# A change to a kernel

A Trainium2 kernel in raw Bass. Each change is traced through the code before it is run; then its result is given, and at the end why.

## The inputs

From the reference program:

~~~python
kernel_name = 'mk_pixart_resid_d4_seqx_r8_5deb8b'
~~~

The reference program's inputs, by name, type and shape:

~~~text
x: float32 [4, 512, 128]
ctx_1024: float32 [4, 77, 128]
condB_tau: float32 [4]
fside_BxS2_0: float32 [4, 77]
condB_pt: float32 [4]
_lenS2: int32 [4]
L0_xcond_Wq: float32 [128, 128]
L0_xcond_bq: float32 [128]
L0_xcond_Wk: float32 [128, 128]
L0_xcond_bk: float32 [128]
L0_xcond_Wv: float32 [128, 128]
L0_xcond_bv: float32 [128]
L0_xcond_Wo: float32 [128, 128]
L0_xcond_bo: float32 [128]
L0_ffn_router_w: float32 [128, 16]
L0_ffn_router_b: float32 [16]
L0_ffn_w1: float32 [16, 128, 256]
L0_ffn_b1: float32 [16, 256]
L0_ffn_w2: float32 [16, 256, 128]
L0_ffn_b2: float32 [16, 128]
L1_xcond_Wq: float32 [128, 128]
L1_xcond_bq: float32 [128]
L1_xcond_Wk: float32 [128, 128]
L1_xcond_bk: float32 [128]
L1_xcond_Wv: float32 [128, 128]
L1_xcond_bv: float32 [128]
L1_xcond_Wo: float32 [128, 128]
L1_xcond_bo: float32 [128]
L1_ffn_Wr: float32 [128, 8]
L1_ffn_br: float32 [8]
L1_ffn_W1: float32 [8, 128, 256]
L1_ffn_b1: float32 [8, 256]
L1_ffn_W2: float32 [8, 256, 128]
L1_ffn_b2: float32 [8, 128]
L2_xcond_W_a: float32 [128, 128]
L2_xcond_W_c: float32 [128, 256]
L2_ffn_in_proj_w: float32 [384, 128]
L2_ffn_in_proj_b: float32 [384]
L2_ffn_out_w: float32 [128, 128]
L2_ffn_out_b: float32 [128]
L2_ffn_ln1_g: float32 [128]
L2_ffn_ln1_b: float32 [128]
L2_ffn_router_w: float32 [8, 128]
L2_ffn_router_b: float32 [8]
L2_ffn_w1: float32 [8, 128, 128]
L2_ffn_b1: float32 [8, 128]
L2_ffn_w2: float32 [8, 128, 128]
L2_ffn_b2: float32 [8, 128]
L2_ffn_ln2_g: float32 [128]
L2_ffn_ln2_b: float32 [128]
L3_xcond_Wq: float32 [128, 128]
L3_xcond_bq: float32 [128]
L3_xcond_Wk: float32 [128, 128]
L3_xcond_bk: float32 [128]
L3_xcond_Wv: float32 [128, 128]
L3_xcond_bv: float32 [128]
L3_xcond_Wo: float32 [128, 128]
L3_xcond_bo: float32 [128]
L3_ffn_gate_w: float32 [16, 128]
L3_ffn_gate_bias: float32 [16]
L3_ffn_w1: float32 [16, 64, 128]
L3_ffn_w2: float32 [16, 128, 64]
L3_ffn_w3: float32 [16, 64, 128]
L3_ffn_ws1: float32 [64, 128]
L3_ffn_ws2: float32 [128, 64]
L3_ffn_ws3: float32 [64, 128]
~~~

## The kernel

This version passes the check below. Parts that the changes do not touch are left out, as marked.

~~~python
from contextlib import ExitStack
import numpy as np
import concourse.bass as bass
from concourse import mybir
from concourse.alu_op_type import AluOpType as ALU
F32 = mybir.dt.float32
BF16 = mybir.dt.bfloat16
U32 = mybir.dt.uint32
I32 = mybir.dt.int32
ACT = mybir.ActivationFunctionType
AX = mybir.AxisListType
P = 128
NB = 4
SQ = 512
TPB = SQ // P
NT = NB * TPB
SK = 77
CK = NB * SK
NH = 16
DK = P // NH
NG = 4
HPG = NH // NG
PAIRS = NH // 2
EPS = 1e-5
ATT_SCALE = float(np.float32(1.0) / np.sqrt(np.float32(DK)))
BIG = 1e30
WINDOW, DEV_POW, MASKED = 16.0, 128.0, 1e9
ATTN, MOE, LOCAL, MHA, GLU = "attn", "moe", "local", "mha", "glu"
LAYERS = [ATTN, MOE, ATTN, MOE, LOCAL, MHA, ATTN, GLU]
NL = len(LAYERS)
ATTN_NO = {0: 0, 2: 1, 6: 2}
EXPERTS = {1: 16, 3: 8, 5: 8, 7: 16}
HIDDEN_CHUNKS = {1: 2, 3: 2, 5: 1}
GLU_PAIRS = 9
ROWS = {}
ROWS_N = 0
# ... lines 37 to 41 left out
CONSTS = {}
CONSTS_N = 0
# ... lines 44 to 47 left out
COLS = {}
COLS_N = 0
# ... lines 50 to 53 left out
WIDE = ("wide0", "wide1")
SMALL = ("small0", "small1")
ACC = ("acc0", "acc1")
BANK = {"wide0": 0, "wide1": 2, "small0": 4, "small1": 5, "acc0": 6, "acc1": 7}
def num_row(h):
    return 32 * (h % 4) + 8 * ((h // 4) % 2) + 16 * (h // 8)
class Slots:
    def __init__(self, made, read):
        self.made, self.read = made, read
        self.uses = dict.fromkeys(BANK, 0)
        self.turn = {}
        self.where = {}
    def take(self, job, kind):
        turn = self.turn.get(kind, 0)
        self.turn[kind] = turn + 1
        slot = kind[turn % len(kind)]
        self.uses[slot] += 1
        self.where[job] = (slot, self.uses[slot])
        return slot
    def before(self, job):
        slot, n = self.where[job]
        return (self.read[slot], n - 1) if n > 1 else None
    def is_made(self, job):
        slot, n = self.where[job]
        return self.made[slot], n
    def is_read(self, job):
        slot, n = self.where[job]
        return self.read[slot], n
    def bank(self, job):
        return BANK[self.where[job][0]]
def build(nc, A, out):
    with ExitStack() as ctx:
        def sb(name, shape, dt=F32):
            return ctx.enter_context(nc.sbuf_tensor("s_" + name, shape, dt))
        def sem(name):
            return ctx.enter_context(nc.semaphore(name))
        PS = ctx.enter_context(nc.psum_tensor("psum_all", [P, 8, 512], F32))
        X = sb("x_resid", [P, NT, P])
        XN = sb("x_normed", [P, NT, P])
        XT = sb("x_turned", [P, NB, SQ])
# ... lines 94 to 113 left out
        QKV = arena[:, 0:6144].rearrange("p (t s c) -> p t s c", t=NB, s=TPB)
        H5 = sb("h5", [P, NT, P])
        PV5 = w1[3][:, :, :].rearrange("p e c -> p (e c)")
        LCTX = w2[3][:, :, :, :].rearrange("p e c d -> p (e c d)").rearrange("p (t j d) -> p t j d", t=NB, j=TPB)
# ... lines 118 to 128 left out
        KB = spare[:, 1078:1078 + 3 * HPG * CK // 2].bitcast(BF16).rearrange("p (j h s) -> p j h s", j=3, h=HPG)
# ... lines 130 to 136 left out
        QS = 3
# ... lines 138 to 145 left out
        ES = 3
        HS = 3
# ... lines 148 to 150 left out
        PROD = (arena[:, 6144:8192], hT[:, 0:2, :, :].rearrange("p a b c -> p (a b c)"))
        drow = hT[0:1, 0, :, :].rearrange("p a b -> p (a b)")[:, 0:3 * CK].rearrange("p (j s) -> p j s", j=3)
        dparts = hT[0:1, 1, 0, 0:3 * CK // 2].bitcast(BF16).rearrange("p (j s) -> p j s", j=3)
        LPT = T1[:, 0:2, :, :].rearrange("p a b c -> p (a b c)").bitcast(F32).rearrange("p (b c) -> p b c", b=NB)
        LS = (T2[:, 0:2, :, :].rearrange("p a b c -> p (a b c)").bitcast(F32)[:, 0:NB * TPB * SK]
              .rearrange("p (b i s) -> p b i s", b=NB, i=TPB))
        C = sb("combine", [P, NT, 16])
# ... lines 158 to 174 left out
        def const(name, n=P):
            a, b = CONSTS[name]
            return consts[0:n, a:b]
        def row(name, n=P):
            a, b = ROWS[name]
            return rows[0:n, a:b]
        def col(name, j=0):
            a = COLS[name][0] + j
            return cols[:, a:a + 1]
        slots = Slots({s: sem(f"made_{s}") for s in BANK}, {s: sem(f"read_{s}") for s in BANK})
        s_x = [sem(f"x_loaded{b}") for b in range(NB)]
        s_dl = sem("delta_loaded")
        s_kw = sem("context_and_key_weights_loaded")
        s_c = sem("consts_loaded")
        s_rows = sem("rows_loaded")
        s_pick = sem("picks_ready")
        s_ob = sem("out_bias_added")
        s_w = {k: sem(f"weights_loaded_{k}") for k in ("a", "m1", "m3", "m5", "m7", "loc")}
        s_out = sem("out_written")
        s_stat = sem("mean_var_ready")
        s_vare = sem("var_eps_ready")
        s_rstd = sem("rstd_ready")
        s_xn = sem("normed_ready")
        s_bo = sem("bo_added")
        s_pool0 = sem("pool_consts_ready")
        s_ones = sem("dve_consts_ready")
        s_delta = sem("delta_parts_ready")
        s_drow = sem("delta_rows_placed")
        s_kb = sem("k_blocks_ready")
        s_ks1 = [sem(f"ks1_placed{a}") for a in range(3)]
        s_ks = [sem(f"ks2_placed{a}") for a in range(3)]
        s_v2 = sem("v2_ready")
        s_q3 = sem("q_parts_ready")
        s_t1 = [sem(f"t1_placed{u}") for u in range(12)]
        s_t2 = [sem(f"t2_placed{u}") for u in range(12)]
        s_nmx = sem("max_ready")
        s_prod = sem("att_out_ready")
        s_lr = sem("logits_ready")
        s_le = sem("logit_exps_ready")
        s_cw = sem("combine_ready")
        s_sil = sem("silu_ready")
        s_glu = sem("glu_hidden_ready")
        s_lg = sem("gauss_arg_ready")
        s_ge = sem("gauss_ready")
        s_gc = sem("gauss_context_ready")
        s_ls = sem("local_scores_ready")
        s_lx = sem("local_exps_ready")
        s_lp = sem("local_probs_ready")
        s_p5 = sem("qk_products_ready")
        s_s5 = sem("mha_shifted_ready")
        s_e5 = sem("mha_exps_ready")
        s_c5 = sem("mha_ctx_ready")
        s_h5 = sem("h_ready")
        s_pin = sem("qkv_ready")
        s_actc = sem("act_chain")
        s_dve = [sem(f"dve_chain{i}") for i in range(NL + 1)]
        s_pv = sem("values_summed")
        s_yglu = sem("glu_summed")
        units = [(L, b) for L in range(NL) for b in range(NB)]
        attn_units = [(L, b) for L, b in units if LAYERS[L] == ATTN]
        n_attn = {u: i for i, u in enumerate(attn_units)}
        moe_units = [(L, b) for L, b in units if LAYERS[L] in (MOE, MHA, GLU)]
        n_moe = {u: i for i, u in enumerate(moe_units)}
        exp_units = [u for u in moe_units if LAYERS[u[0]] == MOE]
        n_exp = {u: i for i, u in enumerate(exp_units)}
        def steps_of(L):
            return PAIRS if LAYERS[L] == ATTN else GLU_PAIRS if LAYERS[L] == GLU else EXPERTS[L]
        def following(u):
            L, b = u
            if b < NB - 1:
                return (L, b + 1)
            return (L + 1, 0) if L + 1 < NL and LAYERS[L + 1] not in (LOCAL, MHA) else None
        def ahead(u, n):
            L, b = u
            v = (L, b + n) if b + n < NB else (L + 1, b + n - NB)
            return v if v[0] < NL and LAYERS[v[0]] == ATTN else None
        PLACES = {
            "pe": {"stats": 0, "norm": 0, "front": 1, "turn": 0, "Q": 2, "M0": 0, "M1": 1, "M2": 2, "M3": 3, "MT": 5, "R": 3, "CT": 7},
            "dve": {"stats": 6, "norm": 7, "front": 0, "turn": 0, "Q": 2, "M0": 0, "M1": 1, "M2": 2, "M3": 3, "MT": 3, "R": 3, "CT": 6},
            "act": {"stats": 0, "norm": 0, "front": 2, "turn": 1, "Q": 3, "M0": 0, "M1": 0, "M2": 0, "M3": 0, "MT": 6, "R": 3, "CT": 7},
        }
        DIVIDE_AT, OUT_AT, ADD_AT = 3, 6, 7
        def plan(u, engine):
            L, b = u
            todo = []
            v = following(u)
            if v:
                todo += [(stage, *v) for stage in (("M0", "M1", "M2", "M3", "MT") if LAYERS[v[0]] == ATTN
                                                   else ("front", "R", "CT"))]
            v = ahead(u, 2)
            if v:
                todo += [(stage, *v) for stage in ("front", "Q")]
            v = ahead(u, 3)
            if v:
                todo += [("stats", *v), ("norm", *v)]
            if L + 1 < NL and LAYERS[L + 1] == LOCAL and b:
                todo += [("front", L + 1, b - 1)]
            todo = [(PLACES[engine]["turn" if x[0] == "front" and LAYERS[x[1]] == ATTN else x[0]], *x) for x in todo]
            todo.sort(key=lambda x: x[0])
            todo = [(x[0] * steps_of(u[0]) // 8, *x[1:]) for x in todo]
            if LAYERS[L] == GLU and engine != "pe":
                todo = [(x[0] + (x[1] in ("R", "CT")), *x[1:]) for x in todo]
            return todo
        BEFORE = ([(stage, 0, 0) for stage in ("keys", "stats", "norm", "front", "Q", "values")]
                  + [(stage, 0, 1) for stage in ("stats", "norm", "front")]
                  + [(stage, 0, 0) for stage in ("M0", "M1", "M2", "M3", "MT")]
                  + [("Q", 0, 1), ("stats", 0, 2), ("norm", 0, 2)])
        norms = [("in", L, b) for stage, L, b in BEFORE if stage == "stats"]
        for L, b in units:
            if LAYERS[L] == LOCAL:
                if b == 0:
                    norms += [("in", L, NB - 1)]
                continue
            if LAYERS[L] == MHA and b == 0:
                norms += [("in", L, c) for c in range(NB)] + [("ln1", L, c) for c in range(NB)]
            norms += [("in", *v) for _, stage, *v in plan((L, b), "dve")
                      if stage == "stats" or stage == "front" and LAYERS[v[0]] != MHA and LAYERS[v[0]] != ATTN]
            if LAYERS[L] == MHA:
                norms.append(("ln2", L, b))
        n_in = {x[1:]: i + 1 for i, x in enumerate(x for x in norms if x[0] == "in")}
        def values_summed(eng, n):
            u, p = divmod(n, PAIRS)
            g = p // 2
            if g % 2:
                eng.wait_ge(*slots.is_made(("PV", *attn_units[u], g // 2)))
            else:
                eng.wait_ge(s_pv, 2 * u + g // 2 + 1)
        def glu_summed(eng, n):
            b, p = divmod(n, GLU_PAIRS)
            if p < GLU_PAIRS - 1:
                eng.wait_ge(s_yglu, (GLU_PAIRS - 1) * b + p + 1)
            else:
                eng.wait_ge(*slots.is_made(("Y", 7, b)))
        block = ctx.enter_context(nc.Block())
        @block.tensor
        def _(pe):
            def start(job, kind):
                slots.take(job, kind)
                w = slots.before(job)
                if w:
                    pe.wait_ge(*w)
                return slots.bank(job)
            def finish(job, ins):
                ins.then_inc(slots.is_made(job)[0], 1)
            def have(job):
                pe.wait_ge(*slots.is_read(job))
            def turn(job, src, ready, value):
                pe.wait_ge(ready, value)
                k = start(job, SMALL)
                for i in range(TPB):
                    mm = pe.transpose(PS[:, k, 128 * i:128 * i + 128], src[:, i, :], ident)
                finish(job, mm)
            def front(L, b):
                turn(("T", L, b), XN[:, TPB * b:TPB * b + TPB, :], s_xn, n_in[L, b])
            def keys(a):
                if a:
                    pe.wait_ge(s_w["a"], 16 * 3)
                else:
                    pe.wait_ge(s_kw, 16 * 2)
                k = start(("K", a), SMALL)
                finish(("K", a), pe.matmul(PS[:, k, 0:CK], wattn[:, a, 1, :], ctxT[:, :], start=True, stop=True))
            def values(a):
                k = start(("V", a), SMALL)
                for b in range(NB):
                    mm = pe.matmul(PS[0:SK, k, 128 * b:128 * b + 128], ctxT[:, SK * b:SK * b + SK],
                                   wattn[:, a, 2, :], start=True, stop=True)
                finish(("V", a), mm)
            def k_prep(a):
                keys(a)
                values(a)
            def project_q(L, b):
                have(("T", L, b))
                k = start(("Q", L, b), SMALL)
                finish(("Q", L, b), pe.matmul(PS[:, k, :], wattn[:, ATTN_NO[L], 0, :], XT[:, b, :],
                                              start=True, stop=True))
            def max_scores(L, b, i):
                u = n_attn[L, b]
                if i == 0:
                    pe.wait_ge(s_t1[u], 16 * 12)
                    pe.wait_ge(s_ks1[ATTN_NO[L]], 16 * 12)
                    pe.wait_ge(s_drow, 16 * 3)
                    pe.wait_ge(s_pool0, 4)
                for g in range(NG):
                    k = start(("M", L, b, i, g), SMALL)
                    o = PS[:, k, 0:HPG * SK].rearrange("p (h s) -> p h s", h=HPG)
                    finish(("M", L, b, i, g),
                           pe.matmul(o, T1[:, u % QS, g, 128 * i:128 * i + 128],
                                     KS1[:, HPG * g:HPG * g + HPG, SK * b:SK * b + SK], start=True, stop=True))
            def turn_max(L, b):
                u = n_attn[L, b]
                pe.wait_ge(s_nmx, u + 1)
                k = start(("MT", L, b), SMALL)
                for i in range(TPB):
                    mm = pe.transpose(PS[0:2 * NH, k, 128 * i:128 * i + 128], nmx2[:, u % 2, i, :], ident)
                finish(("MT", L, b), mm)
            def attn_unit(L, b, hook):
                u = n_attn[L, b]
                def scores(p):
                    k = start(("S", L, b, p), WIDE)
                    for y in range(2):
                        h = 2 * p + y
                        keys = slice(SK * b, SK * b + SK)
                        pe.matmul(PS[0:SK, k + y, :], KS1[:, h, keys], T1[:, u % QS, h // HPG, :],
                                  start=True, stop=False)
                        mm = pe.matmul(PS[0:SK, k + y, :], KS2[:, h, keys], T2[:, u % QS, h // HPG, :],
                                       start=False, stop=True)
                    finish(("S", L, b, p), mm)
                have(("MT", L, b))
                pe.wait_ge(s_t2[u], 16 * 12)
                pe.wait_ge(s_ks[ATTN_NO[L]], 16 * 12)
                pe.wait_ge(s_pick, 1)
                pe.wait_ge(s_v2, ATTN_NO[L] + 1)
                scores(0)
                scores(1)
                for p in range(PAIRS):
                    if p % 2:
                        g = p // 2
                        if g % 2 == 0:
                            k = start(("PV", L, b, g // 2), ACC)
                        have(("S", L, b, p - 1))
                        have(("S", L, b, p))
                        for j in range(HPG):
                            mm = pe.matmul(PS[32 * j:32 * j + 32, k, :], V2[:, b, HPG * g + j, :],
                                           Eexp[:, (PAIRS * u + p - 1 + j // 2) % ES, j % 2, :],
                                           start=(g % 2 == 0), stop=(g % 2 == 1))
                        if g % 2:
                            finish(("PV", L, b, g // 2), mm)
                        else:
                            mm.then_inc(s_pv, 1)
                    if p + 2 < PAIRS:
                        scores(p + 2)
                    hook(p)
            def attn_out(L, b):
                pe.wait_ge(s_prod, n_attn[L, b] + 1)
                k = start(("O", L, b), SMALL)
                for i in range(TPB):
                    mm = pe.matmul(PS[:, k, 128 * i:128 * i + 128], att[:, 5, 128 * i:128 * i + 128],
                                   wattn[:, ATTN_NO[L], 3, :], start=True, stop=True)
                finish(("O", L, b), mm)
            def route(L, b):
                have(("T2" if LAYERS[L] == MHA else "T", L, b))
                if (L, b) == (1, 0):
                    pe.wait_ge(s_w["a"], 16 * 3)
                k = start(("R", L, b), SMALL)
                for i in range(TPB):
                    mm = pe.matmul(PS[:, k, 16 * i:16 * i + EXPERTS[L]], XT[:, b, 128 * i:128 * i + 128], rw[L],
                                   start=True, stop=True)
                finish(("R", L, b), mm)
            def turn_combine(L, b):
                n = n_moe[L, b]
                pe.wait_ge(s_cw, n + 1)
                k = start(("CT", L, b), SMALL)
                for i in range(TPB):
                    if LAYERS[L] == GLU:
                        mm = pe.transpose(PS[0:64, k, 128 * i:128 * i + 128], c7[:, b % 2, i, :], ident)
                    else:
                        mm = pe.transpose(PS[0:EXPERTS[L], k, 128 * i:128 * i + 128],
                                          C[:, TPB * b + i, 0:EXPERTS[L]], ident)
                finish(("CT", L, b), mm)
            def moe_unit(L, b, hook):
                E, NC = EXPERTS[L], HIDDEN_CHUNKS[L]
                pe.wait_ge(s_w[f"m{L}"], 16 * 3)
                def hidden(e):
                    k = start(("H", L, b, e), WIDE)
                    for c in range(NC):
                        mm = pe.matmul(PS[:, k + c, :], w1[L][:, e, 128 * c:128 * c + 128], XT[:, b, :],
                                       start=True, stop=True)
                    finish(("H", L, b, e), mm)
                hidden(0)
                have(("CT", L, b))
                k = start(("B2", L, b), ACC)
                for i in range(TPB):
                    mm = pe.matmul(PS[:, k, 128 * i:128 * i + 128], cT[0:E, b % 2, 128 * i:128 * i + 128],
                                   b2[L][:, :], start=True, stop=True)
                finish(("B2", L, b), mm)
                for e in range(E):
                    if e + 1 < E:
                        hidden(e + 1)
                    k = start(("Y", L, b, e), ACC)
                    have(("H", L, b, e))
                    hs = (E * b + e) % HS
                    for i in range(TPB):
                        for c in range(NC):
                            mm = pe.matmul(PS[:, k, 128 * i:128 * i + 128],
                                           hT[:, hs, c, 128 * i:128 * i + 128],
                                           w2[L][:, e, c, :], start=(c == 0), stop=(c == NC - 1))
                    finish(("Y", L, b, e), mm)
                    hook(e)
            def glu_unit(L, b, hook):
                pe.wait_ge(s_w["m7"], 16 * 3)
                pe.wait_ge(s_pick, 2)
                def hidden(p):
                    k = start(("H", L, b, p), WIDE)
                    pe.matmul(PS[:, k, :], w1[7][:, p, :], XT[:, b, :], start=True, stop=True)
                    finish(("H", L, b, p),
                           pe.matmul(PS[:, k + 1, :], w3_7[:, p, :], XT[:, b, :], start=True, stop=True))
                    k = start(("CB", L, b, p), SMALL)
                    finish(("CB", L, b, p), pe.matmul(PS[:, k, :], pick7[:, 128 * p:128 * p + 128],
                                                      cT7[:, b % 2, :], start=True, stop=True))
                have(("CT", L, b))
                hidden(0)
                hidden(1)
                for p in range(GLU_PAIRS):
                    if p + 2 < GLU_PAIRS:
                        hidden(p + 2)
                    if p == 0:
                        k = start(("Y", L, b), ACC)
                    have(("CB", L, b, p))
                    for i in range(TPB):
                        mm = pe.matmul(PS[:, k, 128 * i:128 * i + 128], gl[:, (GLU_PAIRS * b + p) % 3, 1, 128 * i:128 * i + 128],
                                       w2[7][:, p, :], start=(p == 0 and i == 0), stop=(p == GLU_PAIRS - 1),
                                       skip_group_check=True)
                    if p == GLU_PAIRS - 1:
                        finish(("Y", L, b), mm)
                    else:
                        mm.then_inc(s_yglu, 1)
                    hook(p)
            def local_layer(L):
                pe.wait_ge(s_w["loc"], 16)
                k = start(("E4",), SMALL)
                finish(("E4",), pe.matmul(PS[:, k, 0:CK], wloc[:, 0, :], ctxT[:, :], start=True, stop=True))
                for b in range(NB):
                    if b == NB - 1:
                        front(L, b)
                    have(("T", L, b))
                    have(("E4",))
                    k = start(("LS", b), SMALL)
                    for i in range(TPB):
                        mm = pe.matmul(PS[:, k, SK * i:SK * i + SK], XT[:, b, 128 * i:128 * i + 128],
                                       Eloc[:, SK * b:SK * b + SK], start=True, stop=True)
                    finish(("LS", b), mm)
                for b in range(NB):
                    pe.wait_ge(s_lp, b + 1)
                    k = start(("LT", b), SMALL)
                    for i in range(TPB):
                        mm = pe.transpose(PS[0:SK, k, 128 * i:128 * i + 128], LS[:, b, i, :], ident)
                    finish(("LT", b), mm)
                pe.wait_ge(s_gc, 1)
                for b in range(NB):
                    have(("LT", b))
                    k = start(("LC", b), SMALL)
                    finish(("LC", b), pe.matmul(PS[:, k, :], Gc[:, b, :], LPT[0:SK, b, :],
                                                start=True, stop=True))
                for b in range(NB):
                    have(("LC", b))
                    k = start(("LO", b), SMALL)
                    for i in range(TPB):
                        o = PS[:, k, 128 * i:128 * i + 128]
                        pe.matmul(o, hT[:, b % HS, b // HS, 128 * i:128 * i + 128], wloc[:, 1, :],
                                  start=True, stop=False)
                        mm = pe.matmul(o, XT[:, b, 128 * i:128 * i + 128], wloc[:, 2, :], start=False, stop=True)
                    finish(("LO", b), mm)
            def mha_layer(L):
                for b in range(NB):
                    front(L, b)
                pe.wait_ge(s_w["m5"], 16 * 3)
                for b in range(NB):
                    have(("T", L, b))
                for i in range(TPB):
                    for b in range(NB):
                        k = start(("QKV", b, i), SMALL)
                        finish(("QKV", b, i), pe.matmul(PS[:, k, 0:3 * P], XT[:, b, 128 * i:128 * i + 128],
                                                        win5[:, 0:3 * P], start=True, stop=True))
                pe.wait_ge(s_c5, TPB)
                for b in range(NB):
                    k = start(("AT", b), SMALL)
                    for i in range(TPB):
                        mm = pe.transpose(PS[:, k, 128 * i:128 * i + 128], LCTX[:, b, i, :], ident)
                    finish(("AT", b), mm)
                    have(("AT", b))
                    k = start(("AO", b), SMALL)
                    for i in range(TPB):
                        mm = pe.matmul(PS[:, k, 128 * i:128 * i + 128],
                                       hT[:, b % HS, b // HS, 128 * i:128 * i + 128],
                                       win5[:, 3 * P:4 * P], start=True, stop=True)
                    finish(("AO", b), mm)
                    if b == NB - 2:
                        mha_front(L, 0)
                route(L, 0)
                turn_combine(L, 0)
            def mha_front(L, b):
                turn(("T2", L, b), H5[:, TPB * b:TPB * b + TPB, :], s_h5, b + 1)
            def stage_of(stage, L, b):
                if stage in ("stats", "norm"):
                    pass
                elif stage == "keys":
                    pe.wait_ge(s_c, 16 * 2)
                    keys(0)
                elif stage == "values":
                    values(0)
                elif stage == "front":
                    (mha_front if LAYERS[L] == MHA else front)(L, b)
                elif stage == "Q":
                    project_q(L, b)
                elif stage == "MT":
                    turn_max(L, b)
                elif stage == "R":
                    route(L, b)
                elif stage == "CT":
                    turn_combine(L, b)
                else:
                    max_scores(L, b, int(stage[1]))
            for x in BEFORE:
                stage_of(*x)
            for n, (L, b) in enumerate(units):
                if LAYERS[L] == LOCAL:
                    if b == 0:
                        local_layer(L)
                    continue
                if LAYERS[L] == MHA and b == 0:
                    mha_layer(L)
                todo = plan((L, b), "pe")
                prev = units[n - 1] if n and LAYERS[units[n - 1][0]] == ATTN else None
                def hook(step):
                    for at, *x in todo:
                        if at == step:
                            stage_of(*x)
                    if step == OUT_AT and prev:
                        attn_out(*prev)
                    if step == 3 and (L, b) == (1, 2):
                        k_prep(1)
                    if step == 3 and (L, b) == (3, 1):
                        k_prep(2)
                {ATTN: attn_unit, MOE: moe_unit, MHA: moe_unit, GLU: glu_unit}[LAYERS[L]](L, b, hook)
        @block.vector
        def _(dve):
# ... lines 601 to 603 left out
            def link(ins):
                j = stage[0]
                count[j] += 1
                ins.then_inc(s_dve[j], 1)
                dve.wait_ge(s_dve[j], count[j])
            def made(job):
                dve.wait_ge(*slots.is_made(job))
                return slots.bank(job)
            def read(job, ins):
                ins.then_inc(slots.is_read(job)[0], 1)
            def settled(job):
                dve.wait_ge(*slots.is_read(job))
            def norm_stats(which, L, b, src):
                n = norms.index((which, L, b))
                if n >= 1:
                    dve.wait_ge(s_stat, n)
                for i in range(TPB):
                    ins = dve.bn_stats(stats[:, i, :], src[:, i, :])
                link(ins)
                for i in range(TPB):
                    ins = dve.bn_aggr(mv[:, n % 2, i, :], stats[:, i, :])
                ins.then_inc(s_stat, 1)
            def norm_apply(which, L, b, src, dst):
                n = norms.index((which, L, b))
                dve.wait_ge(s_stat, n + 1)
                dve.wait_ge(s_rstd, n + 1)
                for i in range(TPB):
                    ins = dve.tensor_scalar(dst[:, i, :], src[:, i, :], mv[:, n % 2, i, 0:1], rstd[:, n % 2, i:i + 1],
                                            ALU.subtract, ALU.mult)
                if which == "in":
                    ins.then_inc(s_xn, 1)
                else:
                    link(ins)
            def tiles(t, b):
                return t[:, TPB * b:TPB * b + TPB, :]
            def front_stats(L, b):
                if L == 0:
                    dve.wait_ge(s_x[b], 16)
                norm_stats("in", L, b, tiles(X, b))
            def front_apply(L, b):
                norm_apply("in", L, b, tiles(X, b), tiles(XN, b))
            def front(L, b):
                front_stats(L, b)
                front_apply(L, b)
            def delta_parts():
                link(dve.tensor_scalar(drow[:, 1, :], drow[:, 0, :], ATT_SCALE, None, ALU.mult))
                link(dve.tensor_copy(dparts[:, 0, :], drow[:, 1, :]))
                link(dve.tensor_tensor(drow[:, 2, :], drow[:, 1, :], dparts[:, 0, :], ALU.subtract))
                link(dve.tensor_copy(dparts[:, 1, :], drow[:, 2, :]))
                dve.tensor_tensor(dparts[:, 2, :], drow[:, 2, :], dparts[:, 1, :], ALU.subtract).then_inc(s_delta, 1)
# ... lines 654 to 683 left out
            def k_prep(a):
                keys(a)
                values(a)
            def split_q(L, b):
                u = n_attn[L, b]
                k = made(("Q", L, b))
                if u:
                    dve.wait_ge(s_q3, u)
                else:
                    dve.wait_ge(s_rows, 16 * 4)
                    link(dve.tensor_scalar(tscale[:, :], row("tau"), ATT_SCALE, None, ALU.mult))
# ... lines 695 to 705 left out
            def max_scores(L, b, i):
                u = n_attn[L, b]
                if u >= 1 and i == 0:
                    dve.wait_ge(s_nmx, u)
                for g in range(NG):
                    job = ("M", L, b, i, g)
                    k = made(job)
                    read(job, dve.tensor_reduce(nmx[:, u % 2, i, HPG * g:HPG * g + HPG],
                                                PS[:, k, 0:HPG * SK].rearrange("p (h s) -> p h s", h=HPG),
                                                AX.X, ALU.max, negate=True))
            def max_parts(L, b):
                u = n_attn[L, b]
                settled(("M", L, b, TPB - 1, NG - 2))
                settled(("M", L, b, TPB - 1, NG - 1))
                m = nmx[:, u % 2, :, :]
                link(dve.tensor_copy(nmxh[:, :, :], m))
                dve.tensor_copy(nmx2[:, u % 2, :, 0:NH], nmxh[:, :, :])
                dve.tensor_tensor(nmx2[:, u % 2, :, NH:2 * NH], m, nmxh[:, :, :], ALU.subtract).then_inc(s_nmx, 1)
            def join_heads(L, b):
                u = n_attn[L, b]
                low, high = const("low_rows"), const("high_rows")
                jb = ("PV", L, b, 1)
                settled(("PV", L, b, 0))
                k = made(jb)
                dve.scalar_tensor_tensor(att[:, 2, :], PS[:, k, :], low, att[:, 0, :], ALU.mult, ALU.add)
                read(jb, dve.scalar_tensor_tensor(att[:, 3, :], PS[:, k, :], high, att[:, 1, :], ALU.mult, ALU.add))
            def divide_heads(L, b):
                u = n_attn[L, b]
                settled(("PV", L, b, 1))
                link(dve.reciprocal(att[:, 4, :], att[:, 2, :]))
                link(dve.stream_shuffle(att[:, 2, :], att[:, 4, :], [(i + 16) % 32 for i in range(32)]))
                dve.tensor_tensor(att[:, 5, :], att[:, 3, :], att[:, 2, :], ALU.mult).then_inc(s_prod, 1)
            def add_out(L, b):
                k = made(("O", L, b))
                dve.wait_ge(s_bo, n_attn[L, b] + 1)
                x = tiles(X, b)
                read(("O", L, b), dve.tensor_tensor(x, PS[:, k, :].rearrange("p (i d) -> p i d", i=TPB), x, ALU.add))
                settled(("O", L, b))
            def spread(ap, n):
                return ap.unsqueeze(len(ap.shape)).to_broadcast(list(ap.shape) + [n])
            def over(ap, n):
                return ap.unsqueeze(1).to_broadcast([ap.shape[0], n] + list(ap.shape[1:]))
            def top(values, n=16):
                for i in range(TPB):
                    ins = dve.max(v8[:, i, :], values[:, i, 0:n])
                link(ins)
                for i in range(TPB):
                    ins = dve.max_index(i8[:, i, :], v8[:, i, :], values[:, i, 0:n])
                link(ins)
                link(dve.tensor_copy(if8[:, :, :], i8[:, :, :]))
            def chosen(dst, K, n):
                io = const("iota16")[:, 0:n]
                for i in range(TPB):
                    ins = dve.tensor_tensor(oh[:, i, 0:K, 0:n], over(io, K), spread(if8[:, i, 0:K], n), ALU.is_equal)
                link(ins)
                for i in range(TPB):
                    ins = dve.tensor_reduce(dst[:, i, :], oh[:, i, 0:K, 0:n].rearrange("p k e -> p e k"), AX.X, ALU.add)
                link(ins)
            def logits_of(L, b):
                k = made(("R", L, b))
                E = EXPERTS[L]
                z = PS[:, k, 0:16 * TPB].rearrange("p (i e) -> p i e", i=TPB)[:, :, 0:E]
                read(("R", L, b), dve.tensor_tensor(lg[:, :, 0:E], z, over(row(f"rb{L}"), TPB), ALU.add))
                settled(("R", L, b))
                return lg[:, :, 0:E]
            def route_moe(L, b):
                E = EXPERTS[L]
# ... lines 773 to 781 left out
                mask = r16[:, 1, :, 0:E]
                chosen(mask, 4 if L == 1 else 1, E)
                yield
                dve.wait_ge(s_le, x + 1)
                ex = r16[:, 2, :, 0:E]
                em = r16[:, 3, :, 0:E]
                link(dve.tensor_tensor(em, ex, mask, ALU.mult))
                link(dve.tensor_reduce(r1[:, 0, :], em if L == 1 else ex, AX.X, ALU.add))
                link(dve.reciprocal(r1[:, 1, :], r1[:, 0, :]))
                dve.tensor_tensor(tiles(C, b)[:, :, 0:E], em, spread(r1[:, 1, :], E), ALU.mult).then_inc(s_cw, 1)
                dve.wait_ge(s_cw, n + 1)
            def route_mha(L, b):
                E = EXPERTS[L]
                n = n_moe[L, b]
                z = logits_of(L, b)
                top(z, E)
                yield
                link(dve.tensor_tensor(r1[:, 2, :], if8[:, :, 0], if8[:, :, 1], ALU.max))
                dve.tensor_tensor(tiles(C, b)[:, :, 0:E], over(const("iota16")[:, 0:E], TPB), spread(r1[:, 2, :], E),
                                  ALU.is_equal).then_inc(s_cw, 1)
                dve.wait_ge(s_cw, n + 1)
# ... lines 803 to 839 left out
            def moe_unit(L, b, hook):
                dst = H5 if L == 5 else X
                E = EXPERTS[L]
                k = made(("B2", L, b))
# ... lines 844 to 933 left out
                        read(("QKV", b, i), dve.tensor_tensor(QKV[:, b, i, :], PS[:, k, 0:3 * P], row("in_b"), ALU.add))
                    settled(("QKV", NB - 2, i))
                    settled(("QKV", NB - 1, i))
                    dve.engine_nop().then_inc(s_pin, 1)
                for j in range(TPB):
                    dve.wait_ge(s_p5, j + 1)
                    sc = m5[:, j % 2, 0, :]
                    link(dve.tensor_reduce(sc, PROD[j % 2].rearrange("p (x d) -> p x d", d=DK), AX.X, ALU.add))
                    sc4 = sc.rearrange("p (t s h) -> p t s h", t=NB, s=NB)
                    mx = m5[:, j % 2, 1, 0:NB * NH].rearrange("p (t h) -> p t h", t=NB)
                    link(dve.tensor_reduce(mx, sc4.rearrange("p t s h -> p t h s"), AX.X, ALU.max))
                    for t in range(NB):
                        ins = dve.tensor_tensor(sc4[:, t, :, :], sc4[:, t, :, :], over(mx[:, t, :], NB), ALU.subtract)
                    ins.then_inc(s_s5, 1)
                    dve.wait_ge(s_e5, j + 1)
                    sm = m5[:, j % 2, 1, 64:128].rearrange("p (t h) -> p t h", t=NB)
                    rs = m5[:, j % 2, 1, 128:192].rearrange("p (t h) -> p t h", t=NB)
                    link(dve.tensor_reduce(sm, sc4.rearrange("p t s h -> p t h s"), AX.X, ALU.add))
                    link(dve.reciprocal(rs, sm))
                    for t in range(NB):
                        ins = dve.tensor_tensor(sc4[:, t, :, :], sc4[:, t, :, :], over(rs[:, t, :], NB), ALU.mult)
                    link(ins)
                    pv = PV5.rearrange("p (t s c) -> p t s c", t=NB, s=NB)
                    for t in range(NB):
                        for s in range(NB):
                            ins = dve.tensor_tensor(pv[:, t, s, :].rearrange("p (h d) -> p h d", h=NH),
                                                    spread(sc4[:, t, s, :], DK),
                                                    QKV[:, s, j, 2 * P:3 * P].rearrange("p (h d) -> p h d", h=NH), ALU.mult)
                    link(ins)
                    for t in range(NB):
                        ins = dve.tensor_reduce(LCTX[:, t, j, :], pv[:, t, :, :].rearrange("p s c -> p c s"), AX.X, ALU.add)
                    ins.then_inc(s_c5, 1)
                    dve.wait_ge(s_c5, j + 1)
                def finish_h(b):
                    h = tiles(H5, b)
                    norm_apply("ln1", L, b, h, h)
                    link(dve.tensor_tensor(h, h, over(row("ln1_g"), TPB), ALU.mult))
                    dve.tensor_tensor(h, h, over(row("ln1_b"), TPB), ALU.add).then_inc(s_h5, 1)
                    dve.wait_ge(s_h5, b + 1)
                for b in range(NB):
                    k = made(("AO", b))
                    dve.wait_ge(s_ob, b + 1)
                    h = tiles(H5, b)
                    read(("AO", b), dve.tensor_tensor(h, PS[:, k, :].rearrange("p (i d) -> p i d", i=TPB), tiles(XN, b), ALU.add))
                    settled(("AO", b))
                    norm_stats("ln1", L, b, h)
                    if b:
                        finish_h(b - 1)
                for _ in route_mha(L, 0):
                    pass
                finish_h(NB - 1)
            def stage_of(stage, L, b):
                if stage == "stats":
                    front_stats(L, b)
                elif stage == "norm":
                    front_apply(L, b)
                elif stage == "front":
                    if LAYERS[L] in (MOE, GLU, LOCAL):
                        front(L, b)
                elif stage == "keys":
                    dve.wait_ge(s_c, 16 * 2)
                    keys(0)
                elif stage == "values":
                    values(0)
                elif stage == "Q":
                    split_q(L, b)
                elif stage == "MT":
                    max_parts(L, b)
                elif stage == "R":
                    routing[:] = [{MOE: route_moe, MHA: route_mha, GLU: route_glu}[LAYERS[L]](L, b)]
                    next(routing[0], None)
                elif stage != "CT":
                    max_scores(L, b, int(stage[1]))
            stage[0] = NL
            dve.memset(KS1[96:128, :, :], 0.0).then_inc(s_ones, 1)
            link(dve.memset(g8[:, :, :], -3e38))
            link(dve.memset(c7[:, :, :, 48:64], 0.0))
            link(dve.memset(c7[:, :, :, 48:49], 1.0))
            dve.wait_ge(s_dl, 16)
            delta_parts()
            for x in BEFORE:
                stage_of(*x)
            for n, (L, b) in enumerate(units):
                stage[0] = L
                if LAYERS[L] == LOCAL:
                    if b == 0:
                        local_layer(L)
                    continue
                if LAYERS[L] == MHA and b == 0:
                    mha_layer(L)
                todo = plan((L, b), "dve")
                prev = units[n - 1] if n and LAYERS[units[n - 1][0]] == ATTN else None
                if prev:
                    join_heads(*prev)
                def hook(step):
                    if step == ADD_AT and prev:
                        add_out(*prev)
                    if routing:
                        next(routing[0], None)
                    for at, *x in todo:
                        if at == step:
                            stage_of(*x)
                    if step == DIVIDE_AT and prev:
                        divide_heads(*prev)
                    if step == 3 and (L, b) == (1, 2):
                        k_prep(1)
                    if step == 3 and (L, b) == (3, 1):
                        k_prep(2)
                    if step == 3 and (L, b) == (3, 2):
                        window_prep()
                if LAYERS[L] == ATTN:
                    for p in range(PAIRS):
                        hook(p)
                else:
                    {MOE: moe_unit, MHA: moe_unit, GLU: glu_unit}[LAYERS[L]](L, b, hook)
        @block.scalar
        def _(act):
            chain = [0]
            def made(job):
                act.wait_ge(*slots.is_made(job))
                return slots.bank(job)
            def read(job, ins):
                ins.then_inc(slots.is_read(job)[0], 1)
            def move(job, dst, src):
                k = made(job)
                read(job, nc.scalar.copy(dst, src(k)))
            def front(L, b):
                move(("T", L, b), XT[:, b, :], lambda k: PS[:, k, :])
            def place_max(L, b):
                u = n_attn[L, b]
                move(("MT", L, b), T2[96:128, u % QS, :, :],
                     lambda k: PS[0:2 * NH, k, :].unsqueeze(1).to_broadcast([2 * NH, NG, SQ]))
            def attn_unit(L, b, hook):
                u = n_attn[L, b]
                for p in range(PAIRS):
                    k = made(("S", L, b, p))
                    if PAIRS * u + p >= ES:
                        values_summed(act, PAIRS * u + p - ES)
                    read(("S", L, b, p), nc.scalar.activation(Eexp[:, (PAIRS * u + p) % ES, :, :], PS[0:SK, k:k + 2, :], ACT.Exp))
                    hook(p)
            def part_heads(L, b):
                u = n_attn[L, b]
                k = made(("PV", L, b, 0))
                if u:
                    act.wait_ge(*slots.is_read(("PV", *attn_units[u - 1], 1)))
                nc.scalar.mul(att[:, 0, :], PS[:, k, :], const("high_rows"))
                read(("PV", L, b, 0), nc.scalar.mul(att[:, 1, :], PS[:, k, :], const("low_rows")))
            def route(L, b):
                E = EXPERTS[L]
                if LAYERS[L] == GLU:
                    act.wait_ge(s_cw, n_moe[L, b])
                    k = made(("R", L, b))
                    read(("R", L, b), nc.scalar.activation(r16[:, 0, :, :], PS[:, k, 0:16 * TPB].rearrange("p (i e) -> p i e", i=TPB),
                                                           ACT.Sigmoid))
                elif LAYERS[L] == MOE:
                    act.wait_ge(s_lr, n_exp[L, b] + 1)
                    nc.scalar.activation(r16[:, 2, :, 0:E], r16[:, 0, :, 0:E], ACT.Exp).then_inc(s_le, 1)
            def turn_combine(L, b):
                if LAYERS[L] == GLU:
                    move(("CT", L, b), cT7[:, b % 2, :], lambda k: PS[0:64, k, :])
                else:
                    move(("CT", L, b), cT[0:EXPERTS[L], b % 2, :], lambda k: PS[0:EXPERTS[L], k, :])
            def moe_unit(L, b, hook):
                E, NC = EXPERTS[L], HIDDEN_CHUNKS[L]
                for e in range(E):
                    k = made(("H", L, b, e))
                    n = E * b + e
                    if n >= HS:
                        act.wait_ge(*slots.is_made(("Y", L, (n - HS) // E, (n - HS) % E)))
                    for c in range(NC):
                        ins = nc.scalar.activation(hT[:, n % HS, c, :], PS[:, k + c, :], ACT.Relu if L == 3 else ACT.Gelu,
                                                   bias=col(f"b1_{L}", NC * e + c))
                    read(("H", L, b, e), ins)
                    hook(e)
            def glu_unit(L, b, hook):
                for p in range(GLU_PAIRS):
                    n = GLU_PAIRS * b + p
                    k = made(("H", L, b, p))
                    if n >= 3:
                        m = n - 3
                        act.wait_ge(*slots.is_read(("CB", L, m // GLU_PAIRS, m % GLU_PAIRS)))
                    nc.scalar.activation(gl[:, n % 3, 0, :], PS[:, k, :], ACT.Silu).then_inc(s_sil, 1)
                    hook(p)
            def local_layer(L):
                act.wait_ge(s_lg, 1)
                nc.scalar.activation(gau[:, 2, :], gau[:, 1, :], ACT.Exp, scale=-1.0 / DEV_POW).then_inc(s_ge, 1)
                move(("E4",), Eloc, lambda k: PS[:, k, 0:CK])
                front(L, NB - 1)
                for b in range(NB):
                    act.wait_ge(s_ls, b + 1)
                    nc.scalar.activation(LS[:, b, :, :], LS[:, b, :, :], ACT.Exp).then_inc(s_lx, 1)
# ... lines 1125 to 1132 left out
            def mha_layer(L):
                for b in range(NB):
                    front(L, b)
                for j in range(TPB):
                    act.wait_ge(s_s5, j + 1)
                    sc = m5[:, j % 2, 0, :]
                    nc.scalar.activation(sc, sc, ACT.Exp, scale=ATT_SCALE).then_inc(s_e5, 1)
                for b in range(NB):
                    move(("AT", b), hT[:, b % HS, b // HS, :], lambda k: PS[:, k, :])
                    if b == NB - 2:
                        move(("T2", L, 0), XT[:, 0, :], lambda k: PS[:, k, :])
                turn_combine(L, 0)
            def stage_of(stage, L, b):
                if stage == "front":
                    move(("T2" if LAYERS[L] == MHA else "T", L, b), XT[:, b, :], lambda k: PS[:, k, :])
                elif stage == "MT":
                    place_max(L, b)
                elif stage == "R":
                    route(L, b)
                elif stage == "CT":
                    turn_combine(L, b)
            act.wait_ge(s_c, 16 * 2)
# ... lines 1155 to 1165 left out
            for n, (L, b) in enumerate(units):
                if b == 0 and L:
                    if LAYERS[L - 1] == ATTN:
                        values_summed(act, PAIRS * n_attn[L - 1, NB - 1] + PAIRS - 1)
                    elif LAYERS[L - 1] in (MOE, MHA):
                        act.wait_ge(*slots.is_made(("Y", L - 1, NB - 1, EXPERTS[L - 1] - 1)))
                if LAYERS[L] == LOCAL:
                    if b == 0:
                        local_layer(L)
                    continue
                if LAYERS[L] == MHA and b == 0:
                    mha_layer(L)
                todo = plan((L, b), "act")
                prev = units[n - 1] if n and LAYERS[units[n - 1][0]] == ATTN else None
                def hook(step):
                    for at, *x in todo:
                        if at == step:
                            stage_of(*x)
                    if step == 5 and LAYERS[L] == ATTN:
                        part_heads(L, b)
                {ATTN: attn_unit, MOE: moe_unit, MHA: moe_unit, GLU: glu_unit}[LAYERS[L]](L, b, hook)
        @block.gpsimd
        def _(pool):
# ... lines 1189 to 1200 left out
            for n, (which, L, b) in enumerate(norms):
# ... lines 1202 to 1220 left out
                pool.tensor_tensor(rstd[:, n % 2, :], vare[:, n % 2, :], mhalf[:, :], ALU.pow).then_inc(s_rstd, 1)
                if which == "in" and LAYERS[L] == ATTN:
                    pool.wait_ge(s_xn, n_in[L, b])
                    x = X[:, TPB * b:TPB * b + TPB, :]
# ... lines 1225 to 1227 left out
        def _(sp):
# ... lines 1229 to 1241 left out
            def place(dst, src, done):
                for g in range(NG):
                    sp.dma_start(dst(g), src(g)).then_inc(done, 16)
            def place_keys(K, parts, done):
                for q, part in enumerate(parts):
                    place(lambda g: K[32 * q:32 * q + 32, HPG * g:HPG * g + HPG, :],
                          lambda g: KB[32 * g:32 * g + 32, part, :, :], done)
            def place_queries(u, T, parts, done):
                for q, part in enumerate(parts):
                    place(lambda g: T[32 * q:32 * q + 32, u % QS, g, :],
                          lambda g: qparts[32 * g:32 * g + 32, part, :], done)
            def place_k(a):
                sp.wait_ge(s_kb, a + 1)
                place_keys(KS1, (0, 0, 0), s_ks1[a])
                if a == 0:
                    sp.wait_ge(s_q3, 1)
                    place_queries(0, T2, (0, 1, 0), s_t2[0])
                place_keys(KS2, (1, 1, 2), s_ks[a])
            def place_q(u):
                sp.wait_ge(s_q3, u + 1)
                place_queries(u, T1, (0, 1, 2), s_t1[u])
                place_queries(u, T2, (0, 1, 0), s_t2[u])
# ... lines 1264 to 1272 left out
            for L in (1, 3, 5):
                sp.dma_start(w1[L][:, :, :] if L > 1 else w1[L], A[f"w1_{L}"]).then_inc(s_w[f"m{L}"], 16)
                sp.dma_start(w2[L][:, :, :, :] if L > 1 else w2[L], A[f"w2_{L}"]).then_inc(s_w[f"m{L}"], 16)
                sp.dma_start(b2[L][:, :], A[f"b2_{L}"]).then_inc(s_w[f"m{L}"], 16)
            sp.dma_start(wloc[:, :, :], A["wloc"]).then_inc(s_w["loc"], 16)
# ... lines 1278 to 1298 left out
    def put(name, v):
        a, b = CONSTS[name]
        c[:, a:b] = v
# ... lines 1302 to 1316 left out
def lay_out(i):
    f = {k: np.asarray(v) for k, v in i.items()}
    A = {}
# ... lines 1320 to 1329 left out
    for L in (0, 1, 3):
# ... lines 1331 to 1335 left out
    for L, n, k1, k2, kb in ((1, 0, "w1", "w2", "b2"), (3, 1, "W1", "W2", "b2")):
# ... lines 1337 to 1359 left out
def kernel(**inputs):
# ... lines 1361 to 1366 left out
    args = {k[3:]: nc.dram_tensor(k, v.shape, _mybir.dt.from_np(v.dtype), kind="ExternalInput").ap()
            for k, v in arrays.items()}
    out = nc.dram_tensor("out_0", (NB * SQ, P), F32, kind="ExternalOutput").ap()
# ... lines 1370 to 1373 left out
~~~

## The check

Each version is built for the chip and then run in the instruction-level simulator with its race detector on. The run must end, and the outputs must be finite and agree with the reference within bounds. A version can fail by a data race, a semaphore race, a deadlock, NaN or inf, wrong values, a read of memory that it has not written, or a refusal by the build. The simulator fills memory that was never written with NaN and refuses most reads of bytes that still belong to an earlier tile. The race detector takes semaphore waits and drains, with what follows from them, as order. Queue order serves between TensorE's matmuls and transposes, except in the row-tile case below; on another engine it does not order a compute instruction's write after an earlier compute instruction's read, whatever the distance. It also counts as data races, when nothing orders them, two engines on one PSUM bank and 32-partition quadrant, reads included; two matmuls from different row tiles of one tiling mode into one bank and quadrant; and two Pool instructions in which different Q7 cores both read or both write the same 16 partitions, the cores being counted from each operand's start partition. A wait on an engine's compute instruction covers its earlier compute instructions. Most reads of SBUF or PSUM bytes last written under another tensor's name are refused, padding included.

## Change 1, to the kernel above

~~~diff
--- before.py
+++ after.py
@@ -272,8 +272,9 @@
             todo = [(PLACES[engine]["turn" if x[0] == "front" and LAYERS[x[1]] == ATTN else x[0]], *x) for x in todo]
             todo.sort(key=lambda x: x[0])
             todo = [(x[0] * steps_of(u[0]) // 8, *x[1:]) for x in todo]
-            if LAYERS[L] == GLU and engine != "pe":
-                todo = [(x[0] + (x[1] in ("R", "CT")), *x[1:]) for x in todo]
+            if LAYERS[L] == GLU:
+                at = {"R": 2 if engine == "pe" else 3, "CT": 6 if engine == "pe" else 7}
+                todo = [(at.get(x[1], x[0]), *x[1:]) for x in todo]
             return todo
         BEFORE = ([(stage, 0, 0) for stage in ("keys", "stats", "norm", "front", "Q", "values")]
                   + [(stage, 0, 1) for stage in ("stats", "norm", "front")]
@@ -468,10 +469,10 @@
                     pe.matmul(PS[:, k, :], w1[7][:, p, :], XT[:, b, :], start=True, stop=True)
                     finish(("H", L, b, p),
                            pe.matmul(PS[:, k + 1, :], w3_7[:, p, :], XT[:, b, :], start=True, stop=True))
+                    have(("CT", L, b))
                     k = start(("CB", L, b, p), SMALL)
                     finish(("CB", L, b, p), pe.matmul(PS[:, k, :], pick7[:, 128 * p:128 * p + 128],
                                                       cT7[:, b % 2, :], start=True, stop=True))
-                have(("CT", L, b))
                 hidden(0)
                 hidden(1)
                 for p in range(GLU_PAIRS):
~~~

### Trace

1. Hunk 1, `plan`: for units of layer 7 (9 steps), R and CT get fixed steps, PE 2 and 6, DVE and Activation 3 and 7. Hunk 2, `glu_unit` on PE: `have(("CT", L, b))` moves from before `hidden(0)` to inside `hidden`, after the two H matmuls and before the CB matmul. Touched: SMALL banks 4 and 5, WIDE banks 0 to 3, `s_cw`, `cT7`, `c7`, `r16`. No shape changes.

2. Old steps. PE R is 3*9//8 = 3 and CT is 7*9//8 = 7. DVE R is 3+1 = 4. Activation R is 4 and CT 8. All move one step earlier. `front` stays at PE 1, DVE 0, Activation 2. DVE's CT stage does nothing. Unit (6,3), which prepares (7,0), is ATTN and keeps its plan.

3. Does a generated count shift? `norms` takes only stats and front entries, so `n_in` stands. Slot ordinals come from PE's own takes, and PE's block is traced first, so the new order is the one every engine uses.

4. SMALL takes in one unit, calling the first slot s: CB0 s, CB1 t, CB2 s, CB3 t, T s, CB4 t, R s, CB5 t, CB6 s, CB7 t, CB8 s, CT t. That is twelve takes, so the next unit begins on s again. Before, CB5 was s and R was t. Each `start` waits for the read of the preceding tenant, so bank ownership is handed over completely.

5. Is PE ahead of its inputs at R? `have(("T", L, b))` at hook(2) needs Activation's T copy at its hook(2). PE issued T at hook(1), and Activation's silu 2 needs H2, issued at p=0. No cycle.

6. What must precede R? At p=2, CB4 on t waits for CB3's read. DVE's product 3 needs silu 3, H3 and CB3 (issued at p=1), and `gl` slot 0 free, summed at PE p=0. Activation runs silu 3 before `hook(3)`, where it waits for R. If DVE likewise reads CB3 before its own hook(3), R is issued and nothing is circular. DVE's `glu_unit` is left out, so where its `hook` sits relative to the CB read is not visible. A body that read CB of p only in step p+1 would change this.

7. Middle trip, p=3: CB5 waits for CB4's read, DVE step 4. DVE passes hook(3), which at most needs R's sigmoid. Activation performs it at hook(3) after `s_cw >= n_moe`, a count reached when the current unit's combine was made. Then silu 4 waits for CB1's read, long done. At p=4, CB6 waits for R's read, done at Activation hook(3).

8. CT at PE hook(6): it waits for CB7's read, DVE step 7, with H7 and CB7 issued at p=5, silu 7 before Activation's hook(7), and `gl` slot 1 released by sum 4. It also waits for `s_cw`. How many pieces may `route_glu` have? Its lines are left out, but in (6,3) DVE starts it at step 3 and has hooks 3 to 7, while the old PE took CT before any H of (7,0). Unless unseen lines drain it, the combine arrives within five pieces. Starting at 3 here, the fifth is hook(7), before product 8, so Activation's wait at hook(7), which delays silu 8, does not block it. In the old plan the fifth piece fell at hook(8) with Activation's CT also at 8, the same margin.

9. Moved wait: H0 may now run before `cT7` is written. H reads `w1[7]`, `w3_7` and XT. XT is covered by the T wait in `route`, earlier on PE; the weights by `s_w["m7"]`; the WIDE banks by `start`. CB reads `cT7` and is issued after `have(CT)`, so its read-after-write remains ordered. Repeated waits on a reached value cost nothing in order.

10. Buffer reuse. Activation writes `cT7[:, (b+1)%2]` after CT(b+1) is made, and PE matmuls complete in program order, so the CB readers of b-1 are finished. `c7` of the same parity was read by CT(b-1), before CBs whose completion DVE has waited for. Sigmoid into `r16[:, 0]` keeps its `s_cw` wait against earlier DVE reads.

11. Last trip, b=3: `following` gives None, so no R or CT is placed. `hidden` waits for CT(7,3), copied at Activation step 7 of b=2.

12. Weighing: the printed lines leave no race and no stale read. The riskiest spot is R at PE hook(2) behind CB3's read; Activation's silu 3 before its hook closes the visible half, and the half inside DVE's unseen body leaves some deadlock risk. The riskiest access, the CB read of `cT7`, is closed by the relocated `have(("CT", L, b))`. A pass is forecast.

Verdict before the run: it passes the check (chance of passing: 66 in 100).

### Result

The version deadlocked.

~~~text
DeadlockException: Deadlock detected!
simulate(): machine quiescent with 44 timeline(s) still parked — deadlock:
  core 0 I-3774: parked on SemWait { wait: SyncWait { sync_type: semaphore, id: 109, ant_name: Some("read_small1"), wait_mode: sem_ge_imm, wait_value: Some(172), wait_reg: None }, receive_overhead_ns: 29 }
  core 0 I-7420: parked on SemWait { wait: SyncWait { sync_type: semaphore, id: 103, ant_name: Some("made_small1"), wait_mode: sem_ge_imm, wait_value: Some(173), wait_reg: None }, receive_overhead_ns: 11 }
  core 0 I-8854: parked on SemWait { wait: SyncWait { sync_type: semaphore, id: 101, ant_name: Some("made_wide1"), wait_mode: sem_ge_imm, wait_value: Some(117), wait_reg: None }, receive_overhead_ns: 4 }
[cut]
~~~

## Trying a fix

PE (I-3774) waits for `read_small1` 172, DVE (I-7420) for `made_small1` 173, Activation (I-8854) for `made_wide1` 117, which is H(7,1,0). The message is cut. Unit (7,0) begins after 333 SMALL takes and also carries `attn_out(6,3)` at `OUT_AT`. CB8 becomes small1's use 172. The change puts CT at PE step 6, ahead of O in the hook, so CT takes small0 and O small1's use 173. O waits for CB8's read; DVE waits for O in `add_out` at hook(7), likely before product 8. Before, O took small0 behind CB7. A repair must keep O off CB8. Merely swapping O and CT puts CT behind CB8, while Activation waits for CT before silu 8. Issuing O at step 5 in GLU units avoids both.

~~~diff
--- before.py
+++ after.py
@@ -591,5 +591,5 @@
                         if at == step:
                             stage_of(*x)
-                    if step == OUT_AT and prev:
+                    if step == OUT_AT - (LAYERS[L] == GLU) and prev:
                         attn_out(*prev)
                     if step == 3 and (L, b) == (1, 2):
~~~

O then takes small1 behind CB6, CB8 takes small0 behind CB7, and CT takes small1 behind O, which DVE reads at hook(7) without needing CT or silu 8. `s_prod` comes from DVE hook(3). The halted run had already made CT(7,1) with DVE in hook(7), so the combine arrives in time. The added risk is CB7's read falling after hook(7), but the original O on CB7's slot needed that order too. Later units carry no O. A pass is likely. Chance of passing: 88 in 100.

The patched version passed the check.

The pass confirms that O at PE step 5 ends the deadlock on these inputs; the patched version was not run on a chip. It cures the fault. PE now reaches O's waits before issuing H8 and CB8, and CT's `start` waits for O's read. "A repair must keep O off CB8" is too strong: DVE could wait for O after reading CB8. Nor is "CB7's read falling after hook(7)" a new cycle, since O waits for CB6. DVE's product order was guessed, since its `glu_unit` is left out; the halted run bears it out, with DVE waiting for O while CB8's read was still missing.

## Why change 1 failed

The rule comes from the code: a slot's new tenant waits for the last one's read, so that read must not stand behind a wait for the new tenant. Before the change, O's place behind CB7 protected `add_out`. These are plain semaphore waits in program order, so a chip would hang too; the Trainium skill's page on debugging hangs lists unsatisfiable waits as a cause.

The trace in hindsight. Step 4 went wrong. It counted "twelve takes, so the next unit begins on s again", which leaves out O. In (7,0) `hook` also runs `if step == OUT_AT and prev: attn_out(*prev)`, so there are thirteen takes and the next unit begins on the other slot. Its sentence on bank ownership checked exclusion, not whether each awaited read could occur.

No step visited `attn_out` or DVE's `add_out`, although `OUT_AT, ADD_AT = 6, 7` and the order of `todo` before `attn_out` are printed.

Step 8 examined CT at hook 6 only for `s_cw` and CB7. Its "the same margin" is false for (7,0): DVE's `hook` runs `add_out` before `next(routing[0], None)`, so a fifth piece at hook 7 would wait behind O, which PE issued only after CT. CT was made in the failing run, so the combine had come by hook 6. Step 12 placed the deadlock risk at R behind CB3's read; the run got past R. In the patched version O precedes CT, so even a piece at hook 7 would not close a cycle.

To carry over. When a change moves a job that takes a slot in a rotating set, list all takes around it, including those made by other branches of the same hook. For each job that gets a new predecessor in its slot, check that the predecessor's read does not stand behind a wait for that job, on the same engine or through the waits of another.
